# A change to a kernel

A Trainium2 kernel in raw Bass. Each change is traced through the code before it is run; then its result is given, and at the end why.

## The inputs

The reference program's inputs, by name, type and shape:

~~~text
x: float32 [12500, 64]
src: int32 [212500]
dst: int32 [212500]
edge_attr_64: float32 [212500, 64]
edge_weight: float32 [212500]
L0_gnn_Wf1: float32 [64, 64]
L0_gnn_bf1: float32 [64]
L0_gnn_Wf2: float32 [64, 64]
L0_gnn_bf2: float32 [64]
L0_gnn_Wl: float32 [64, 64]
L0_gnn_bl: float32 [64]
L0_gnn_gamma: float32 [64]
L0_gnn_beta: float32 [64]
L1_gnn_W1: float32 [64, 64]
L1_gnn_b1: float32 [64]
L1_gnn_W2: float32 [64, 64]
L1_gnn_b2: float32 [64]
~~~

## The kernel

This version passes the check below. Parts that the changes do not touch are left out, as marked.

~~~python
from contextlib import ExitStack
import concourse.bass as bass
from concourse import mybir
F32 = mybir.dt.float32
BF16 = mybir.dt.bfloat16
I32 = mybir.dt.int32
ALU = mybir.AluOpType
ACT = mybir.ActivationFunctionType
AX = mybir.AxisListType
P = 128
D = 64
T = 8
S = 4
# ... lines 14 to 20 left out
FAR = float(1 << 20)
CAPT = 18
CAP = CAPT * P
KEEP = 15 * P
STRIDE = CAP + T
RW = 3 * D + 4
RUN = 26
EXTRA = 30
# ... lines 29 to 39 left out
def program(nc, n_nodes, n_edges, x, x_t, src, dst, dst_next, dst_rows, firsts, group_dst, ew, rbf, w, out, wxh_rows, x1_rows, sorted_rows, q_block_row,
            seed_rows, rel_rows, region_rows, run_rows, key_rows, part_rows):
    NB, NBP, NG, NQ = sizes(n_nodes, n_edges)
    NT = NG * T
# ... lines 44 to 52 left out
    with ctx:
# ... lines 54 to 109 left out
        edges_space = sb("edges_space", [P, 11 * NT // 2])
        src_i, dst_i = (edges_space[:, k * NT:(k + 1) * NT].bitcast(I32) for k in range(2))
        ew_s = edges_space[:, 2 * NT:3 * NT]
        hi_s, lo_s, hi_d, lo_d, far = (
            edges_space[:, 3 * NT + k * (NT // 2):3 * NT + (k + 1) * (NT // 2)].bitcast(BF16) for k in range(5))
        meta_f = edges_space[:, 0:2 * NT].rearrange("p (n k) -> p n k", k=2)
        meta_b = edges_space[:, 0:2 * NT].bitcast(BF16).rearrange("p (n k) -> p n k", k=4)
        start_f = edges_space[:, 3 * NT + NT // 2:3 * NT + 3 * (NT // 2)]
        moved = edges_space[:, 2 * NT:2 * NT + NT // 2].bitcast(BF16)
        octet_blocks = edges_space[:, 2 * NT + NT // 2:2 * NT + NT // 2 + NG].bitcast(BF16).rearrange("p (g k) -> p g k", k=2)
# ... lines 120 to 125 left out
        node_iota = sb("node_iota", [P, 2])
        node_iota_i = sb("node_iota_i", [P, 2], I32)
        iota = sb("iota", [P, 2 * P], BF16)
        iota_rep = sb("iota_rep", [P, P, RUN], BF16)
        block_iota = sb("block_iota", [P, NB, T], BF16)
# ... lines 131 to 133 left out
        node_1, block_row, extra_row, flag_f, low, high, bad = (scalars[:, k:k + 1] for k in range(7))
        ident_b = sb("ident_b", [P, P], BF16)
        ones = sb("ones", [P, P], BF16)
        ones_f = sb("ones_f", [P, P])
        tri = sb("tri", [P, P], BF16)
        not_tri = sb("not_tri", [P, P], BF16)
# ... lines 140 to 180 left out
        below = spaces[0][:, NT:2 * NT]
        dst_rows_i = spaces[0][:, NT:NT + GH * T * P].bitcast(I32)
        FZ = (CAP - KEEP) // P * RW // 2
# ... lines 184 to 198 left out
            def step(ins):
                ins.then_inc(s, 1)
                n[0] += 1
                e.wait_ge(s, n[0])
# ... lines 203 to 212 left out
        def counting(layer, hi):
# ... lines 214 to 224 left out
            def vector(e):
# ... lines 226 to 232 left out
                with e.Fori(0, NG // (2 * HG)) as i:
                    for u in range(2):
                        e.wait_ge(c_mm[u], i + 1)
                        for n, of, to in ((NA, eighth, eighth_of), (8, place, place_of)):
                            tiles_ = of[:, bass.ds(i * (2 * HG * T) + u * HG * T, HG * T)]
                            last = e.tensor_tensor(
                                to[u][:, :, :, :],
                                tiles_.rearrange("p (g t) -> p g t", t=T).unsqueeze(2).broadcast_to([P, HG, n, T]),
                                iota[:, 0:n].unsqueeze(1).unsqueeze(3).broadcast_to([P, HG, n, T]), ALU.is_equal)
# ... lines 242 to 247 left out
                step(e.tensor_scalar(at_block, iota[0:M, 0:T], row_f[0:M, 0:1], None, ALU.is_equal))
                step(e.tensor_tensor(pair.rearrange("p (b t) -> p b t", t=T),
                                     ps_cnt[0:M, 0:8 * T].rearrange("p (b t) -> p b t", t=T),
                                     at_block[:, None, :].broadcast_to([M, 8, T]), ALU.mult))
                step(e.tensor_reduce(at_block, pair.rearrange("p (b t) -> p b t", t=T), AX.X, ALU.add))
                step(e.tensor_scalar(block_of, iota[0:M, 0:NA], row_f[0:M, 1:2], None, ALU.is_equal))
                step(e.tensor_tensor(spread.rearrange("p (a b) -> p a b", b=8),
                                     block_of.unsqueeze(2).broadcast_to([M, NA, 8]),
                                     at_block[:, None, :].broadcast_to([M, NA, 8]), ALU.mult))
                e.wait_ge(c_tot, 2)
                step(e.tensor_copy(cnt[0][:, :], ps_rank[:, 0:NB]))
                step(e.tensor_scalar(cnt[0][:, :], cnt[0][:, :], float(ROWS_Q - 1), None, ALU.add))
# ... lines 260 to 271 left out
                step(e.tensor_tensor(
                    q_cmp[:, :, :], a[:, None, :].broadcast_to([P, QC, NB]),
                    q_num[:, :].unsqueeze(2).broadcast_to([P, QC, NB]), ALU.is_le))
                step(e.tensor_reduce(q_blk[:, :], q_cmp[:, :, :], AX.X, ALU.add))
                step(e.tensor_copy(q_blk_i[:, :], q_blk[:, :]))
                step(e.tensor_tensor(b[:, :], a[:, :], cnt[0][:, :], ALU.subtract))
                step(e.tensor_scalar(run[:, :], b[:, :], float(ROWS_Q), None, ALU.mult))
# ... lines 279 to 298 left out
                    e.dma_start(q_block_row[0, :].rearrange("(c p) -> p c", p=P), q_blk_i[:, :]).then_inc(c_dma, 16)
                e.wait_ge(c_dma, 16)
                e.dma_start(q_row[:, :], q_block_row).then_inc(c_dma2, 16)
                e.wait_ge(c_dma2, 16)
            return vector, tensor, scalar
        first = stage_sems(1)
        s_const, s_in, s_x, s_zero, s_fill, s_d, s_pool, s_meta, s_ends, s_rel, s_bad, s_sum, s_keys, s_rep = (
            first(f"s_{k}") for k in ("const", "in", "x", "zero", "fill", "d", "pool", "meta", "ends", "rel", "bad", "sum", "keys",
                                      "rep"))
        w_f, w_b, w_add, w_hi, w_r1, w_mid, w_lo = (
            first(f"wxh_{k}") for k in ("f", "b", "add", "hi", "r1", "mid", "lo"))
        w_parts, r_out = first("wxh_parts"), first("rel_out")
        WX = 4
        w_ld = [first(f"wxh_ld{u}") for u in range(WX)]
        ps_wxh = [ps_f, ps_x]
        wxh_rest = [f_s[:, :, :], rest[:, :].rearrange("p (t d) -> p t d", d=D)]
        x_by_feature = [in_t[:, :], hid_t[:, :], *(window[:, u * T * P:(u + 1) * T * P].bitcast(F32) for u in range(2))]
        wxh_f = agg[:, :, :]
        fill = sorted_rows.rearrange("(c p r) w -> c p (r w)", p=P, r=FR)
        GN = NBP // T
        def set_up():
            memsets = ((ident, 0.0), (ident_b, 0.0), (ones, 1.0), (ones_f, 1.0), (zeros, 0.0), (shift, 0.0),
                       (eps, 1e-5), (sorted_i, 0), (local_i, 0), (near_i, 0))
            made = 3 + len(memsets) + 1
            with nc.Block() as block:
                @block.gpsimd
                def _(e):
                    e.iota(iota_i, pattern=[[1, 2 * P]], base=0, channel_multiplier=0).then_inc(s_pool, 1)
                    e.iota(node_iota_i[:, :], pattern=[[P, 2]], base=0, channel_multiplier=1).then_inc(s_pool, 1)
                    e.iota(q_num_i[:, :], pattern=[[P, QC]], base=0, channel_multiplier=1).then_inc(s_pool, 1)
                    for t, v in memsets:
                        e.memset(t[:, :], v).then_inc(s_pool, 1)
                    e.memset(before8[:, :, :], 1.0).then_inc(s_pool, 1)
                    e.wait_ge(s_pool, made)
                    for t in (ident, ident_b):
                        e.affine_select(out=t[:, :], in_=t[:, :], compare_op=ALU.not_equal, fill=1.0,
                                        base=0, pattern=[[-1, P]], channel_multiplier=1).then_inc(s_const, 1)
                    e.affine_select(out=shift[:, :], in_=shift[:, :], compare_op=ALU.not_equal, fill=1.0,
                                    base=EXTRA, pattern=[[-1, P]], channel_multiplier=1).then_inc(s_const, 1)
                    e.affine_select(out=tri[:, :], in_=ones[:, :], compare_op=ALU.is_gt, fill=0.0,
                                    base=0, pattern=[[1, P]], channel_multiplier=-1).then_inc(s_const, 1)
                    e.affine_select(out=before8[:, :, :], in_=before8[:, :, :], compare_op=ALU.is_gt, fill=0.0,
                                    base=0, pattern=[[1, T], [-1, T]], channel_multiplier=0).then_inc(s_const, 1)
                @block.sync
                def _(e):
                    e.dma_start(dst_rows_i[0:GP, :], dst_rows).then_inc(s_rel, 16)
                    e.dma_start(firsts_i[0:GP, :], firsts).then_inc(s_rel, 16)
                    e.dma_start(group_dst_i[:, :], group_dst.broadcast_to([P, 2 * NG])).then_inc(s_ends, 16)
                    for t, a in ((src_i, src), (dst_i, dst), (next_i, dst_next), (ew_s, ew)):
                        e.dma_start(t[:, :], a).then_inc(s_in, 16)
                    e.dma_start(xs[:, :, :], x.rearrange("(b p) d -> p b d", p=P)).then_inc(s_x, 16)
                    e.wait_ge(s_zero, 1)
                    regions = region_rows[0:(NB - 1) * STRIDE, :].rearrange("(b r) w -> b r w", r=STRIDE)[:, KEEP:CAP, :]
                    e.dma_start(regions.rearrange("b (p k) w -> p b (k w)", p=P),
                                fill_zeros[:, None, :].broadcast_to([P, NB - 1, FZ])).then_inc(s_fill, 16)
                    e.dma_start(region_rows[(NB - 1) * STRIDE:(NB - 1) * STRIDE + CAP, :].rearrange("(p c k) w -> p c (k w)", p=P, k=FZ // (RW // 2)),
                                fill_zeros[:, None, :].broadcast_to([P, CAPT // (FZ // (RW // 2)), FZ])).then_inc(s_fill, 16)
                    e.dma_start(run_rows[NB * CAP:NB * CAP + TAIL, :], fill_zeros[0:TAIL, 0:SW // 2].bitcast(BF16)).then_inc(s_fill, 16)
                    for g in range(GN):
                        e.wait_ge(w_lo, g + 1)
                        e.dma_start(part_rows[g * T * P:(g + 1) * T * P, :].rearrange("(b p) w -> p b w", p=P),
                                    wxh[:, g * T:(g + 1) * T, :, :].rearrange("p b c d -> p b (c d)")).then_inc(w_parts, 16)
                    e.wait_ge(s_fill, 48)
                    e.wait_ge(s_x, 16)
                    e.wait_ge(w_parts, 16 * GN)
                @block.scalar
                def _(e):
                    for k, a in w.items():
                        e.dma_start(wts[k][:, :], a).then_inc(w_b, 16)
                    def load(g):
                        if g >= WX:
                            e.wait_ge(w_f, g - WX + 1)
                        e.dma_start(x_by_feature[g % WX], x_t[g * P:(g + 1) * P, :]).then_inc(w_ld[g % WX], 16)
                    def high_part(g):
                        e.wait_ge(w_add, g + 1)
                        e.copy(wxh[:, g * T:(g + 1) * T, 0, :], wxh_f[:, g * T:(g + 1) * T, :]).then_inc(w_hi, 1)
                    def middle_part(g):
                        e.wait_ge(w_r1, g + 1)
                        e.copy(wxh[:, g * T:(g + 1) * T, 1, :], wxh_rest[g % 2]).then_inc(w_mid, 1)
                    for g in range(WX):
# ... lines 379 to 388 stand in the diff
                            load(g + WX)
# ... lines 390 to 398 stand in the diff
                    def products(g):
                        e.wait_ge(w_ld[g % WX], 16 * (g // WX + 1))
                        if g >= 2:
                            e.wait_ge(w_add, g - 1)
                        for k in range(T // 2):
                            last = e.matmul(ps_wxh[g % 2][:, k * P:(k + 1) * P], x_by_feature[g % WX][:, k * P:(k + 1) * P],
                                            wts["wl"][:, :], start=True, stop=True)
                        last.then_inc(w_f, 1)
                    products(0)
                    products(1)
                    e.wait_ge(s_const, 5)
                    e.wait_ge(s_bad, 1)
                    e.matmul(ps_h[:, P:2 * P], ones_f[:, :], diag[:, :], start=True, stop=True).then_inc(s_sum, 1)
                    for g in range(2, GN):
                        products(g)
                @block.vector
                def _(e):
                    e.memset(fill_zeros, 0.0).then_inc(s_zero, 1)
                    step = stepper(e, s_d)
                    e.wait_ge(s_pool, made)
                    step(e.tensor_copy(iota[:, :], iota_i))
                    step(e.tensor_copy(q_num[:, :], q_num_i[:, :]))
                    step(e.tensor_copy(node_iota[:, :], node_iota_i[:, :]))
                    e.wait_ge(s_ends, 16)
                    first, spread = (t[:, :] for t in group_ends)
                    step(e.tensor_copy(first, group_dst_i[:, 0:NG]))
                    step(e.tensor_copy(spread, group_dst_i[:, NG:2 * NG]))
                    step(e.tensor_tensor(spread, spread, first, ALU.subtract))
                    step(e.tensor_reduce(high, spread, AX.X, ALU.max))
                    step(e.tensor_scalar(flag_f, high, P - 0.5, None, ALU.is_lt))
                    step(e.tensor_scalar(first, first, float((NB - 1) * P), None, ALU.min))
                    step(e.tensor_copy(base_i[:, :], first))
                    e.wait_ge(s_rel, 32)
                    step(e.tensor_scalar(firsts_f[0:GP, :], firsts_i[0:GP, :], float((NB - 1) * P), None, ALU.min))
                    for h in range(GH):
                        group = slice(h * T * P, (h + 1) * T * P)
                        last = e.tensor_scalar(rel[0:GP, group], dst_rows_i[0:GP, group], firsts_f[0:GP, h:h + 1], None, ALU.subtract)
                    last.then_inc(s_rel, 1)
                    e.wait_ge(s_in, 64)
                    for a, hi, lo in ((src_i, hi_s, lo_s), (dst_i, hi_d, lo_d)):
                        step(e.tensor_scalar(shifted, a[:, :], 7, None, ALU.logical_shift_right))
                        step(e.tensor_copy(hi[:, :], shifted))
                        step(e.tensor_scalar(shifted, a[:, :], P - 1, None, ALU.bitwise_and))
                        step(e.tensor_copy(lo[:, :], shifted))
                    step(e.tensor_tensor(below, next_i, dst_i, ALU.is_lt))
                    e.sem_inc(s_keys, 1)
                    step(e.tensor_reduce(bad, below, AX.X, ALU.add))
                    e.wait_ge(s_const, 5)
                    e.tensor_scalar(diag[:, :], ident[:, :], bad, None, ALU.mult).then_inc(s_bad, 1)
                    def add(g):
                        e.wait_ge(w_f, g + 1)
                        e.tensor_tensor(wxh_f[:, g * T:(g + 1) * T, :], ps_wxh[g % 2].rearrange("p (t d) -> p t d", d=D),
                                        wts["bl"][:, None, :].broadcast_to([P, T, D]), ALU.add).then_inc(w_add, 1)
                    def rest_part(g):
                        blocks = slice(g * T, (g + 1) * T)
                        e.wait_ge(w_hi, g + 1)
                        if g >= 2:
                            e.wait_ge(w_lo, g - 1)
                        e.tensor_tensor(wxh_rest[g % 2], wxh_f[:, blocks, :], wxh[:, blocks, 0, :], ALU.subtract).then_inc(w_r1, 1)
                    def low_part(g):
                        blocks = slice(g * T, (g + 1) * T)
                        e.wait_ge(w_mid, g + 1)
                        e.tensor_tensor(wxh[:, blocks, 2, :], wxh_rest[g % 2], wxh[:, blocks, 1, :], ALU.subtract).then_inc(w_lo, 1)
                    e.wait_ge(w_b, 16 * len(w))
                    for g in range(GN + 2):
                        if g < GN:
                            add(g)
                        if 0 <= g - 1 < GN:
                            rest_part(g - 1)
                        if 0 <= g - 2 < GN:
                            low_part(g - 2)
                    grouped = lambda a: a.rearrange("p (g t) -> p g t", t=T)
                    e.wait_ge(s_sum, 1)
                    step(e.tensor_reduce(low, ps_h[:, P:2 * P], AX.X, ALU.max))
                    step(e.scalar_tensor_tensor(out=sorted_i[:, :], in0=low, scalar=0.5, in1=flag_f,
                                                op0=ALU.is_lt, op1=ALU.mult))
                    step(e.tensor_scalar(far[:, :], hi_s[:, :], float(NB), FAR, ALU.is_ge, ALU.mult))
# ... lines 476 to 494 stand in the diff
                    step(e.memset(onehot[1][:, :, :], 0.0))
                    step(e.memset(ps_rank[:, NB * TQ:NB * (TQ + 1)], 0.0))
        def reload(layer):
            in_, d_, x_, u_ = (shared_sem(f"reload_{k}") for k in ("in", "d", "x", "u"))
            word = tmp_space[:, 0:NT].bitcast(I32)
            gate = only_if(flag_of(layer), False)
            with nc.Block() as block:
                @block.sync
                @gate
                def _(e):
                    for t, a in ((src_i, src), (dst_i, dst), (ew_s, ew)):
                        e.dma_start(t[:, :], a).then_inc(in_, 16)
                    e.wait_ge(in_, 48)
                    if layer == 0:
                        e.dma_start(wxh_rows.rearrange("(b p) d -> p b d", p=P), wxh_f).then_inc(x_, 16)
                        e.wait_ge(x_, 16)
                    if layer:
                        e.dma_start(x1_rows.rearrange("(b p) d -> p b d", p=P), x1[:, 0:NB, :]).then_inc(x_, 16)
                        e.wait_ge(x_, 16)
                @block.vector
                @gate
                def _(e):
                    step = stepper(e, d_)
                    e.wait_ge(in_, 48)
                    for a, hi, lo in ((src_i, hi_s, lo_s), (dst_i, hi_d, lo_d)):
                        step(e.tensor_scalar(word, a[:, :], 7, None, ALU.logical_shift_right))
                        step(e.tensor_copy(hi[:, :], word))
                        step(e.tensor_scalar(word, a[:, :], P - 1, None, ALU.bitwise_and))
                        step(e.tensor_copy(lo[:, :], word))
                    step(e.tensor_scalar(far[:, :], hi_s[:, :], float(NB), FAR, ALU.is_ge, ALU.mult))
                @block.scalar
                @gate
                def _(e):
                    if layer:
                        e.copy(agg[:, 0:NB, :], x1[:, 0:NB, :]).then_inc(u_, 1)
        def count_again(layer, hi):
            vector, tensor, scalar = counting(layer, hi)
            gate = only_if(flag_of(layer), False)
            with nc.Block() as block:
                block.vector(gate(vector))
                block.tensor(gate(tensor))
                block.scalar(gate(scalar))
        def messages(layer, hi, lo, idx, table):
            rows_, gathered_, rbf_ = (S, T, W), (S, T, D), (S, T * D)
            found = carve(layer, rows_, gathered_, rbf_)
            rows, gathered, rbf_s = found[0:S], found[S:2 * S], found[2 * S:3 * S]
            xg, sc = ([sem(f"m{layer}_{k}_{j}") for j in range(S)] for k in ("xg", "sc"))
            ld = [shared_sem(f"m_ld_{j}") for j in range(S)]
            pad = shared_sem("m_pad")
            gi, m, lo_w, oh, rk, bs, rn, ww, pr, pr2, c1, c2, c3, po, h1, si, f2, f1 = (
                shared_sem(f"m_{k}") for k in (
                    "gi", "m", "lo", "oh", "rk", "bs", "rn", "ww", "pr", "pr2", "c1", "c2", "c3", "po",
                    "h1", "si", "f2", "f1"))
            gate = only_if(flag_of(layer), False)
            passes = NG // S
            tiles = lambda i, j: bass.ds(i * (S * T) + j * T, T)
            def sync(e):
                r = rbf.rearrange("(b p) n -> b p n", p=P)
                with e.Fori(0, passes) as i:
                    for j in range(S):
                        e.wait_ge(h1, count_of(i, j, S))
                        own_part = slice(j % BATCH * T * D, (j % BATCH + 1) * T * D)
                        e.dma_start(rbf_s[j], r[bass.ds(i * (S // BATCH) + j // BATCH, 1), :, own_part]
                                    .rearrange("b p n -> (b p) n")).then_inc(ld[j], 16)
            def scalar(e):
                with e.Fori(0, passes) as i:
                    for j in range(S):
                        e.wait_ge(sc[j], i * (16 * T) + 16 * T)
                        e.copy(rows[j][:, :, D], lo[:, tiles(i, j)]).then_inc(lo_w, 1)
                        if layer == 0:
                            e.wait_ge(f2, count_of(i, j, 1))
                            e.wait_ge(h1, count_of(i, j))
                            e.activation(hid_t[:, :], ps_h[:, :], ACT.Silu, bias=wts["bf1"][:, 0:1]).then_inc(si, 1)
                if layer == 0:
                    e.copy(agg[:, :, :], xs[:, :, :])
            def tensor(e):
                with e.Fori(0, passes) as i:
                    for j in range(S):
                        e.wait_ge(rn, count_of(i, j, 1))
                        e.wait_ge(oh, count_of(i, j))
                        for t in range(T):
                            e.matmul(ps_rank[:, 0:NB], tri[:, :], onehot[j % 2][:, t, :],
                                     start=(t == 0), stop=(t == T - 1))
                        for t in range(T):
                            last = e.matmul(ps_cnt[:, 0:NB], ones[:, :], onehot[j % 2][:, t, :],
# ... lines 580 to 592 left out
            def vector(e):
                with e.Fori(0, passes) as i:
                    for j in range(S):
# ... lines 596 to 600 left out
                        e.tensor_tensor(onehot[j % 2][:, :, :], hi[:, at].unsqueeze(2).broadcast_to([P, T, NB]),
                                        iota[:, None, 0:NB].broadcast_to([P, T, NB]), ALU.is_equal).then_inc(oh, 1)
                        e.wait_ge(c3, count_of(i, j, 1))
                        e.tensor_tensor(same[:, :, :], hi[:, at].unsqueeze(2).broadcast_to([P, T, T]),
                                        hi[:, at].unsqueeze(1).broadcast_to([P, T, T]), ALU.is_equal).then_inc(c1, 1)
                        e.wait_ge(c1, count_of(i, j))
                        e.tensor_tensor(same[:, :, :], same[:, :, :], before8[:, :, :], ALU.mult).then_inc(c2, 1)
# ... lines 608 to 617 left out
                        e.tensor_tensor(masked[:, :, :], onehot[j % 2][:, :, :],
                                        base[:, None, :].broadcast_to([P, T, NB]), ALU.mult).then_inc(ww, 1)
# ... lines 620 to 635 left out
                        other = f_s[:, :, :] if layer == 0 else ew_s[:, at].unsqueeze(2).broadcast_to([P, T, D])
                        e.tensor_tensor(rows[j][:, :, 0:D], rows_in, other, ALU.mult).then_inc(m, 1)
# ... lines 638 to 692 left out
        def sorted_messages():
# ... lines 694 to 723 left out
            with nc.Block() as block:
# ... lines 725 to 749 left out
                def _(e):
                    seed(e, si, fe, hw, mw)
                    def hidden(i, j):
                        e.wait_ge(f2, count_of(i, j, 2))
                        e.wait_ge(h1, count_of(i, j))
                        e.activation(hid[j % 2][:, :], ps_hid[j % 2], ACT.Silu, bias=wts["bf1"][:, 0:1]).then_inc(si, 1)
                    def filters(i, j):
                        e.wait_ge(m, count_of(i, j, 2))
                        e.wait_ge(f2, count_of(i, j))
                        e.activation(filters_t[j % 2], ps_f[:, :], ACT.Identity, bias=wts["bf2_col"][:, 0:1]).then_inc(fe, 1)
                    def high_part(i, j):
                        e.wait_ge(sc[j], i * (16 * T) + 16 * T)
                        e.wait_ge(bk, count_of(i, j))
                        e.copy(rows_b[j][:, :, 0:D], msg).then_inc(hw, 1)
                    def middle_part(i, j):
                        e.wait_ge(r1, count_of(i, j))
                        e.copy(rows_b[j][:, :, D:2 * D], left).then_inc(mw, 1)
# ... lines 767 to 785 left out
                def _(e):
                    seed(e, rk, h1, f2, xw, bk)
                    empty = block_iota[:, :, :].rearrange("p n t -> p (n t)")[:, 0:PAIRS]
# ... lines 789 to 793 left out
                    def blocks(i, j):
                        e.wait_ge(ww, count_of(i, j, 1))
                        for t in range(0, T, TQ):
                            e.matmul(counts, not_tri[:, :], onehot_n((j + 1) % 2)[:, :, t:t + TQ], start=(t == 0), stop=False)
                        e.wait_ge(oh, count_of(i, j))
                        for t in range(0, T, TQ):
                            e.matmul(counts, tri[:, :], onehot_n(j % 2)[:, :, t:t + TQ], start=False, stop=(t + TQ == T))
# ... lines 801 to 804 left out
                        last = e.matmul(ps_pairs[0:NB, NB * TQ:PAIRS], block_of_octet[j % 2][:, 1, :], moved[:, tiles(i, j)],
# ... lines 806 to 844 left out
                    for t in range(0, T, TQ):
                        last = e.matmul(counts, not_tri[:, :], onehot_n((S - 1) % 2)[:, :, t:t + TQ],
# ... lines 847 to 851 left out
                def _(e):
                    seed(e, oh, ob, wi, c1, c2, c3, bs, ba, ww, pr, pr2, po, m, r1, lw, me)
                    def block_onehot(i, j):
                        e.wait_ge(rk, count_of(i, j, 1))
                        e.wait_ge(ww, count_of(i, j, 2))
                        e.tensor_tensor(onehot_n(j % 2), hi_s[:, tiles(i, j)].unsqueeze(1).broadcast_to([P, NB, T]),
                                        block_iota[:, :, :], ALU.is_equal).then_inc(oh, 1)
                        e.tensor_tensor(block_of_octet[j % 2][:, :, :], iota[:, None, 0:NB].broadcast_to([P, 2, NB]),
                                        octet_blocks[:, bass.ds(i * S + j, 1), :].rearrange("p g k -> p (g k)").unsqueeze(2)
                                        .broadcast_to([P, 2, NB]), ALU.is_equal).then_inc(ob, 1)
                    def node_window(i, j):
                        e.wait_ge(rl[j // BATCH], i * 16 + 16)
                        e.wait_ge(xw, count_of(i, j, 2))
                        e.tensor_scalar(window_t[:, j % 2, :], rel_of[j],
                                        node_iota[:, 0:1], None, ALU.is_equal).then_inc(wi, 1)
                    def earlier(i, j):
                        at = tiles(i, j)
                        e.wait_ge(c3, count_of(i, j, 1))
                        e.tensor_tensor(same[:, :, :], hi_s[:, at].unsqueeze(2).broadcast_to([P, T, T]),
                                        hi_s[:, at].unsqueeze(1).broadcast_to([P, T, T]), ALU.is_equal).then_inc(c1, 1)
                        e.wait_ge(sc[j], i * (16 * T) + 16 * T)
                        e.tensor_copy(rows_f[j][:, :, RW // 2 - 2:RW // 2], meta_f[:, at, :]).then_inc(me, 1)
                        e.wait_ge(c1, count_of(i, j))
                        e.tensor_tensor(same[:, :, :], same[:, :, :], before8[:, :, :], ALU.mult).then_inc(c2, 1)
                    def positions(i, j):
# ... lines 877 to 887 left out
                        e.tensor_tensor(masked_n, onehot_n(j % 2), base_ps.unsqueeze(2).broadcast_to([P, NB, T]),
                                        ALU.mult).then_inc(ww, 1)
# ... lines 890 to 895 left out
                        e.scalar_tensor_tensor(out=pos[j][:, :], in0=rank8[:, :], scalar=float(CAP), in1=start_f[:, tiles(i, j)],
                                               op0=ALU.min, op1=ALU.add).then_inc(po, 1)
                    def products(i, j):
# ... lines 899 to 901 left out
                        e.tensor_tensor(product, ps_x[:, :], filters_t[j % 2], ALU.mult).then_inc(m, 1)
                    def rest_part(i, j):
                        e.wait_ge(lw, count_of(i, j, 1))
                        e.wait_ge(hw, count_of(i, j))
                        e.tensor_tensor(left, msg, rows_b[j][:, :, 0:D], ALU.subtract).then_inc(r1, 1)
                    def low_part(i, j):
                        e.wait_ge(mw, count_of(i, j))
                        e.tensor_tensor(rows_b[j][:, :, 2 * D:3 * D], left, rows_b[j][:, :, D:2 * D],
                                        ALU.subtract).then_inc(lw, 1)
# ... lines 911 to 936 left out
                    step(e.tensor_scalar(flag_f, high, float(CAP) + 0.5, None, ALU.is_lt))
                    step(e.scalar_tensor_tensor(out=local_i[:, :], in0=low, scalar=float(KEEP) - 0.5, in1=flag_f,
                                                op0=ALU.is_gt, op1=ALU.mult))
# ... lines 940 to 964 left out
        valid = edges_space[:, KW + NB * CAPT + NB:KW + NB * CAPT + NB + NB * RUN // 2].bitcast(BF16).rearrange(
            "p (c r) -> p c r", r=RUN)
        spare = edges_space[:, KW + NB * CAPT + NB + NB * RUN // 2:11 * NT // 2]
        x1_parts = tmp_space[:, 0:NB * PARTS * D // 2].bitcast(BF16).rearrange("p (b c d) -> p b c d", c=PARTS, d=D)
        by_part = lambda ps: ps[:, 0:PARTS * D].rearrange("p (c d) -> p d c", c=PARTS)
        def region_sums():
# ... lines 971 to 985 left out
            chosen, not_past = (a[0:NB, b:b + NB * EXTRA].rearrange("p (c n) -> p c n", n=EXTRA)
# ... lines 987 to 1000 left out
            with nc.Block() as block:
# ... lines 1002 to 1004 left out
                def _(e):
                    for b in range(NB):
# ... lines 1007 to 1009 left out
                        e.dma_start(ring_f[b % R], region_rows[b * STRIDE:b * STRIDE + CAP, :].rearrange("(p t) w -> p (t w)", p=P)
# ... lines 1011 to 1013 left out
                def _(e):
                    for b in range(NB):
                        to = slice(b * CAPT, (b + 1) * CAPT)
                        e.wait_ge(ld[b % R], 16 * (b // R + 1))
                        e.copy(keys[:, :, to], ring_b[b % R][:, :, 3 * D:3 * D + 2].rearrange("p t k -> p k t")).then_inc(kc, 1)
                        e.copy(ew_k[:, to], ring_t[b % R][:, :, RW // 2 - 1]).then_inc(kd, 1)
                @block.tensor
                @gate
                def _(e):
                    for b in range(NB):
# ... lines 1024 to 1027 left out
                        if b == STARTS - 2:
                            e.wait_ge(d_, n_counts)
                            e.matmul(ps_rank[0:NB, 0:NB], tri[0:NB, 0:NB], extras_b, start=True, stop=True)
                            e.matmul(ps_cnt[:, 0:NB], ones[0:NB, :], extras_b, start=True, stop=True).then_inc(tot, 1)
                        if b == LOOKUP:
                            e.wait_ge(d_, n_starts)
                            e.matmul(ps_table[:, 0:2 * NB], zeros[0:NB, :], iota[0:NB, 0:2 * NB], start=True, stop=False)
                            for c in range(NB):
                                e.matmul(ps_table[0:EXTRA, 2 * c:2 * c + 2], chosen[:, c, :], firsts[:, c, :],
# ... lines 1037 to 1048 left out
                def _(e):
                    step = stepper(e, d_)
                    e.memset(keys[:, :, NB * CAPT:KW], 0.0)
                    def pair_counts():
                        step(e.tensor_reduce(by_octet, ps_pairs[0:NB, 0:NB * TQ].rearrange("p (n t) -> p n t", t=TQ), AX.X, ALU.add))
                        step(e.tensor_scalar(late, ps_pairs[0:NB, NB * TQ:PAIRS], -1.0, None, ALU.add))
                        step(e.tensor_tensor(late_blocks, block_iota[0:NB, :, :], late[:, None, :].broadcast_to([NB, NB, T]),
# ... lines 1056 to 1058 left out
                        step(e.tensor_scalar(late_counts, late_counts, -1.0, None, ALU.mult))
                    def counts():
# ... lines 1061 to 1069 left out
                        step(e.tensor_tensor(starts, a, pairs, ALU.subtract))
                        step(e.tensor_scalar(starts, starts, block_row[0:NB, :], None, ALU.add))
                        step(e.tensor_scalar(extras, pairs, (LEVELS + 1) * RUN + 0.5, 4.0 * EXTRA, ALU.is_gt, ALU.mult))
                        for k in range(LEVELS):
                            step(e.scalar_tensor_tensor(out=extras, in0=pairs, scalar=(k + 1) * RUN + 0.5, in1=extras,
                                                        op0=ALU.is_gt, op1=ALU.add))
                        step(e.tensor_copy(extras_b, extras))
                    def places_of_extras():
# ... lines 1078 to 1080 left out
                        step(e.tensor_scalar(near_i[:, :], high, EXTRA + 0.5, None, ALU.is_lt))
                        step(e.tensor_tensor(ends_, ranks, extras, ALU.add))
                        places_ = iota[0:NB, None, 0:EXTRA].broadcast_to([NB, NB, EXTRA])
                        step(e.tensor_tensor(chosen, places_, ranks.unsqueeze(2).broadcast_to([NB, NB, EXTRA]), ALU.is_ge))
                        step(e.tensor_tensor(not_past, places_, ends_.unsqueeze(2).broadcast_to([NB, NB, EXTRA]), ALU.is_lt))
                        step(e.tensor_tensor(chosen, chosen, not_past, ALU.mult))
                        step(e.tensor_copy(mains[:, :, 0], starts))
                        step(e.tensor_copy(mains[:, :, 1], pairs))
                        step(e.tensor_scalar(ranks, ranks, -1.0, float(RUN), ALU.add, ALU.mult))
                        step(e.tensor_tensor(firsts[:, :, 0], starts, ranks, ALU.subtract))
                        step(e.tensor_tensor(firsts[:, :, 1], pairs, ranks, ALU.add))
                    def lists():
                        e.wait_ge(tab, 1)
                        listed = ps_table[:, 0:2 * NB].rearrange("p (c k) -> p c k", k=2)
                        step(e.tensor_scalar(run_row, listed[:, :, 0], extra_row, None, ALU.add))
                        step(e.tensor_scalar(base[:, :], listed[:, :, 1], extra_row, None, ALU.subtract))
                        step(e.tensor_tensor(valid, iota[:, None, 0:RUN].broadcast_to([P, NB, RUN]),
                                             base[:, :].unsqueeze(2).broadcast_to([P, NB, RUN]), ALU.is_lt))
# ... lines 1099 to 1125 left out
        def split_x1():
# ... lines 1127 to 1134 left out
            with nc.Block() as block:
# ... lines 1136 to 1145 left out
                def _(e):
                    for k, (ps, a, b) in enumerate(halves):
                        e.wait_ge(kt, k + 1)
                        e.copy(across[:, a:b, :], ps[:, 0:(b - a) * (P // 2)].bitcast(BF16).rearrange("p (c q) -> p c q", q=P)
                               ).then_inc(ke, 1)
                    for c, at in enumerate(chunks):
                        e.copy(x1_parts[:, at, 0, :], x1[:, at, :]).then_inc(h_, 1)
                        if c:
                            e.wait_ge(r_, c)
                            e.copy(x1_parts[:, chunks[c - 1], 1, :], agg[:, chunks[c - 1], :]).then_inc(m_, 1)
                    e.wait_ge(r_, len(chunks))
                    e.copy(x1_parts[:, chunks[-1], 1, :], agg[:, chunks[-1], :]).then_inc(m_, 1)
                @block.gpsimd
                @gate
                def _(e):
                    for c, at in enumerate(chunks):
                        e.wait_ge(h_, c + 1)
                        e.tensor_tensor(agg[:, at, :], x1[:, at, :], x1_parts[:, at, 0, :], ALU.subtract).then_inc(r_, 1)
                @block.vector
                @gate
                def _(e):
                    for c, at in enumerate(chunks):
                        e.wait_ge(m_, c + 1)
                        e.tensor_tensor(x1_parts[:, at, 2, :], agg[:, at, :], x1_parts[:, at, 1, :], ALU.subtract).then_inc(l_, 1)
# ... lines 1170 to 1176 left out
        def source_rows():
# ... lines 1178 to 1180 left out
            key_bc = [spaces[1][:, u * (CAP // 2):(u + 1) * (CAP // 2)].bitcast(BF16) for u in range(KB)]
            at = KB * CAP // 2
# ... lines 1183 to 1198 left out
            with nc.Block() as block:
# ... lines 1200 to 1202 left out
                def _(e):
                    def load(b):
                        if b >= KB:
                            e.wait_ge(oh, 2 * (b - KB) + 2)
                        e.dma_start(key_bc[b % KB], key_rows[b * CAPT:(b + 1) * CAPT, :].rearrange("(o t) p -> o (t p)", o=1)
                                    .broadcast_to([P, CAP])).then_inc(ld[b % KB], 16)
                    for b in range(KB):
                        load(b)
                    for b in range(NB):
# ... lines 1212 to 1215 left out
                        e.dma_start(run_rows[b * CAP:(b + 1) * CAP, :].rearrange("(p t) w -> p (t w)", p=P),
# ... lines 1217 to 1221 left out
                def _(e):
                    def select(n):
# ... lines 1224 to 1227 left out
                        e.tensor_scalar(which[n % 2], key_bc[b % KB][:, (n % 2) * U * P:(n % 2 + 1) * U * P], node_1, None,
                                        ALU.is_equal).then_inc(oh, 1)
                    def multiply(n):
# ... lines 1231 to 1234 left out
                        e.tensor_tensor(msg[n % 2], ps_rows[n % 2],
                                        ew_k[:, n * U:(n + 1) * U].unsqueeze(2).broadcast_to([P, U, D]),
                                        ALU.mult).then_inc(m, 1)
                    def low_part(n):
                        e.wait_ge(mw, n + 1)
                        to = rows_b[n // 2 % OB][:, half(n), :]
                        e.tensor_tensor(to[:, :, 2 * D:3 * D], left[n % 3], to[:, :, D:2 * D], ALU.subtract).then_inc(lw, 1)
# ... lines 1242 to 1264 left out
                def _(e):
                    def high_part(n):
                        b = n // 2
                        if n % 2 == 0:
# ... lines 1269 to 1272 left out
                            e.copy(rows_b[b % OB][:, :, 3 * D], keys[:, 1, b * CAPT:(b + 1) * CAPT]).then_inc(dw, 1)
                        e.wait_ge(m, n + 1)
                        e.copy(rows_b[b % OB][:, half(n), 0:D], msg[n % 2]).then_inc(hw, 1)
                    def middle_part(n):
                        e.wait_ge(r1, n + 1)
                        e.copy(rows_b[n // 2 % OB][:, half(n), D:2 * D], left[n % 3]).then_inc(mw, 1)
# ... lines 1279 to 1285 left out
                def _(e):
                    e.memset(flat[:, 0:OB * CAPT * SW // 2], 0.0).then_inc(z_, 1)
                    for n in range(NU):
# ... lines 1289 to 1291 left out
                        e.tensor_tensor(left[n % 3], msg[n % 2], rows_b[n // 2 % OB][:, half(n), 0:D],
                                        ALU.subtract).then_inc(r1, 1)
        def run_sums():
            own = stage_sems(1)
            R = 5
            size = RUN * SW // 2
            at = P * RUN + RUN
# ... lines 1299 to 1301 left out
            half = P * RUN // 2
            places = [spaces[1][:, u * half:(u + 1) * half].bitcast(BF16).rearrange("p (n t) -> p n t", t=RUN)
                      for u in range(2)]
            place = [spaces[1][:, 2 * half + u * (RUN // 2):2 * half + (u + 1) * (RUN // 2)].bitcast(BF16) for u in range(2)]
# ... lines 1306 to 1309 left out
            with nc.Block() as block:
# ... lines 1311 to 1313 left out
                def _(e):
                    def gather(c):
# ... lines 1316 to 1318 left out
                        e.indirect_dma_start(
                            out=ring_d[c % R], out_offset=None, in_=run_rows,
                            in_offset=bass.IndirectOffsetOnAxis(ap=run_row[:, c:c + 1], axis=0),
                            bounds_check=NB * CAP, oob_is_err=False).then_inc(xg[c % R], 16)
# ... lines 1323 to 1331 left out
                def _(e):
# ... lines 1333 to 1336 left out
                    for c in range(NB):
# ... lines 1338 to 1340 left out
                        e.tensor_tensor(place[c % 2], ring_b[c % R][:, :, 3 * D], valid[:, c, :], ALU.mult).then_inc(pl, 1)
# ... lines 1342 to 1344 left out
                        e.tensor_tensor(places[c % 2], place[c % 2].unsqueeze(1).broadcast_to([P, P, RUN]),
# ... lines 1346 to 1351 left out
                def _(e):
                    for c in range(NB):
# ... lines 1354 to 1356 left out
                        for t in range(RUN):
                            last = e.matmul(ps_sum[c % 4][:, 0:PARTS * D], places[c % 2][:, :, t],
                                            ring_b[c % R][:, t, 0:PARTS * D], start=(t == 0), stop=(t == RUN - 1))
                        last.then_inc(mm, 1)
        def reduce_rows(layer):
# ... lines 1362 to 1386 left out
            with nc.Block() as block:
# ... lines 1388 to 1401 left out
                def _(e):
                    seed(e, p1, p2, ev, n=LOADS)
                    def first_part(i, u):
                        e.wait_ge(ld[u], i * 16 + 16)
                        e.wait_ge(mm, pair(i, 2 * u + 1, 2 * LOADS))
                        e.copy(parts[u][0], data[u]).then_inc(p1, 1)
                    def second_part(i, u):
                        e.wait_ge(r1, slot(i, u))
                        e.wait_ge(r1_v, slot(i, u))
                        e.copy(parts[u][1], left[u]).then_inc(p2, 1)
                    def take_sums(i, u):
                        e.wait_ge(ac, group(i, 4 * u + 3, 8))
                        e.wait_ge(mm, pair(i, 2 * u + 1))
                        e.copy(sums[u % 2], slot_sums(u)).then_inc(ev, 1)
# ... lines 1416 to 1431 left out
                def _(e):
                    seed(e, r1, n=LOADS)
                    seed(e, ac, n=4 * LOADS)
                    def first_part(i, u):
                        e.wait_ge(p3, slot(i, u, LOADS))
                        e.wait_ge(p1, slot(i, u))
                        e.tensor_tensor(left[u][:, pool_tiles, :], data[u][:, pool_tiles, :],
                                        parts[u][0][:, pool_tiles, :], ALU.subtract).then_inc(r1, 1)
# ... lines 1440 to 1477 left out
                def _(e):
                    seed(e, oh, n=2 * LOADS)
                    seed(e, p3, r1_v, n=LOADS)
                    def first_part(i, u):
                        e.wait_ge(p3, slot(i, u, LOADS))
                        e.wait_ge(p1, slot(i, u))
                        e.tensor_tensor(left[u][:, vector_tiles, :], data[u][:, vector_tiles, :],
                                        parts[u][0][:, vector_tiles, :], ALU.subtract).then_inc(r1_v, 1)
                    def rows_onehot(i, u, k):
                        e.wait_ge(mm, pair(i, 2 * u + k, 2))
                        place = q_rows[u][:, 2 * k:2 * k + 2, :, D:D + 1]
                        e.tensor_tensor(q_onehot[k],
                                        place.rearrange("p q t w -> p (q t) w").broadcast_to([P, 2 * TQ, P]),
                                        iota[:, None, 0:P].broadcast_to([P, 2 * TQ, P]), ALU.is_equal).then_inc(oh, 1)
                    def sums_of(i, u, ahead):
# ... lines 1493 to 1495 left out
                        e.tensor_tensor(parts[u][2], left[u], parts[u][1], ALU.subtract).then_inc(p3, 1)
# ... lines 1497 to 1505 left out
        def center(e, step, at):
# ... lines 1507 to 1509 left out
            step(e.tensor_scalar(mean, mean, 1.0 / D, None, ALU.mult))
            return e.tensor_tensor(a, a, mean.unsqueeze(2).broadcast_to([P, n, D]), ALU.subtract)
        def sum_squares(e, at):
            return e.tensor_reduce(stat[0][:, at], tmp[:, at, :], AX.X, ALU.add)
        def root(e, at):
            return e.activation(stat[1][:, at], stat[0][:, at], ACT.Sqrt, scale=1.0 / D, bias=eps[:, 0:1])
        def scale(e, step, to, at):
            step(e.reciprocal(stat[0][:, at], stat[1][:, at]))
            by = stat[0][:, at].unsqueeze(2).broadcast_to([P, at.stop - at.start, D])
            return e.tensor_tensor(to[:, at, :], agg[:, at, :], by, ALU.mult)
# ... lines 1520 to 1526 left out
        def node_update():
# ... lines 1528 to 1534 left out
            with nc.Block() as block:
# ... lines 1536 to 1577 left out
                def _(e):
                    step = stepper(e, g_)
                    for c, at in enumerate(chunks):
# ... lines 1581 to 1583 left out
                        step(e.tensor_tensor(a, a, bc(wts["gamma"], at), ALU.mult))
# ... lines 1585 to 1607 left out
        def node_mlp():
# ... lines 1609 to 1614 left out
            with nc.Block() as block:
# ... lines 1616 to 1661 left out
                def _(e):
                    def hidden(g):
# ... lines 1664 to 1668 left out
                        e.activation(hid_t[:, :], ps_h[:, :], ACT.Relu, bias=wts["b1"][:, 0:1]).then_inc(re, 1)
# ... lines 1670 to 1687 left out
        count_again(0, hi_s)
        messages(0, hi_s, lo_s, dst_i, wxh_rows)
# ... lines 1690 to 1697 left out
        count_again(1, hi_d)
        messages(1, hi_d, lo_d, src_i, x1_rows)
        reduce_rows(1)
        node_mlp()
def kernel(x, src, dst, edge_attr_64, edge_weight, L0_gnn_Wf1, L0_gnn_bf1, L0_gnn_Wf2, L0_gnn_bf2, L0_gnn_Wl,
# ... lines 1703 to 1708 left out
    NB, NBP, NG, NQ = sizes(n_nodes, n_edges)
# ... lines 1710 to 1763 left out
    run_rows = nc.dram_tensor("run_rows", (NB * CAP + TAIL, SW), BF16).ap()
# ... lines 1765 to 1771 left out
~~~

## The check

Each version is built for the chip and then run in the instruction-level simulator with its race detector on. The run must end, and the outputs must be finite and agree with the reference within bounds. A version can fail by a data race, a semaphore race, a deadlock, NaN or inf, wrong values, a read of memory that it has not written, or a refusal by the build. The simulator fills memory that was never written with NaN and refuses most reads of bytes that still belong to an earlier tile.

## Change 1, to the kernel above

~~~diff
--- before.py
+++ after.py
@@ -379,10 +379,6 @@
                         load(g)
                     e.wait_ge(s_rel, 33)
                     e.dma_start(rel_rows.rearrange("(q n) p -> q (n p)", n=GH * T), rel[0:GP, :]).then_inc(r_out, 16)
-                    e.wait_ge(s_keys, 1)
-                    e.activation(meta_b[:, :, 0], lo_s, ACT.Identity, bias=1.0).then_inc(s_meta, 1)
-                    e.activation(meta_b[:, :, 1], lo_d, ACT.Identity, bias=1.0).then_inc(s_meta, 1)
-                    e.copy(meta_f[:, :, 1], ew_s).then_inc(s_meta, 1)
                     for g in range(GN):
                         high_part(g)
                         if g + WX < GN:
@@ -390,9 +386,13 @@
                         if g:
                             middle_part(g - 1)
                     middle_part(GN - 1)
+                    e.wait_ge(s_keys, 1)
+                    e.copy(meta_f[:, :, 1], ew_s).then_inc(s_meta, 1)
+                    e.activation(meta_b[:, :, 0], lo_s, ACT.Identity, bias=1.0).then_inc(s_rep, 1)
+                    e.activation(meta_b[:, :, 1], lo_d, ACT.Identity, bias=1.0).then_inc(s_rep, 1)
                     e.copy(iota_rep[:, :, :], iota[:, 1:P + 1].unsqueeze(2).broadcast_to([P, P, RUN])).then_inc(s_rep, 1)
                     e.wait_ge(r_out, 16)
-                    e.wait_ge(s_rep, 1)
+                    e.wait_ge(s_rep, 3)
                 @block.tensor
                 def _(e):
                     e.wait_ge(w_b, 16 * len(w))
@@ -476,19 +476,20 @@
                     first_blocks = grouped(hi_d[:, :])[:, :, 0:1]
                     step(e.tensor_tensor(grouped(below), grouped(hi_d[:, :]), first_blocks.broadcast_to([P, NG, T]),
                                          ALU.not_equal))
-                    e.wait_ge(s_meta, 3)
+                    step(e.tensor_copy(block_iota[:, :, :], iota[:, 0:NB].unsqueeze(2).broadcast_to([P, NB, T])))
+                    step(e.tensor_tensor(not_tri[:, :], ones[:, :], tri[:, :], ALU.subtract))
+                    step(e.tensor_scalar(node_1, node_iota[:, 0:1], 1.0, None, ALU.add))
+                    step(e.tensor_scalar(block_row, node_iota[:, 0:1], float(CAP), None, ALU.mult))
+                    step(e.tensor_scalar(extra_row, node_iota[:, 0:1], float(EXTRA), float(RUN), ALU.is_lt, ALU.mult))
+                    step(e.tensor_tensor(extra_row, extra_row, node_iota[:, 0:1], ALU.mult))
+                    e.wait_ge(s_meta, 1)
                     step(e.scalar_tensor_tensor(out=moved, in0=hi_s, scalar=1.0, in1=below, op0=ALU.add, op1=ALU.mult))
                     last_blocks = grouped(hi_d[:, :])[:, :, T - 1:T]
                     step(e.tensor_copy(octet_blocks[:, :, 0:1], first_blocks))
                     step(e.scalar_tensor_tensor(out=octet_blocks[:, :, 1:2], in0=last_blocks, scalar=1.0,
                                                 in1=grouped(below)[:, :, T - 1:T], op0=ALU.add, op1=ALU.mult))
                     step(e.tensor_scalar(octet_blocks[:, :, 1:2], octet_blocks[:, :, 1:2], -1.0, None, ALU.add))
-                    step(e.tensor_copy(block_iota[:, :, :], iota[:, 0:NB].unsqueeze(2).broadcast_to([P, NB, T])))
-                    step(e.tensor_tensor(not_tri[:, :], ones[:, :], tri[:, :], ALU.subtract))
-                    step(e.tensor_scalar(node_1, node_iota[:, 0:1], 1.0, None, ALU.add))
-                    step(e.tensor_scalar(block_row, node_iota[:, 0:1], float(CAP), None, ALU.mult))
-                    step(e.tensor_scalar(extra_row, node_iota[:, 0:1], float(EXTRA), float(RUN), ALU.is_lt, ALU.mult))
-                    step(e.tensor_tensor(extra_row, extra_row, node_iota[:, 0:1], ALU.mult))
+                    e.wait_ge(s_rep, 1)
                     step(e.tensor_scalar(start_f, hi_s, float(NB), float(STRIDE), ALU.min, ALU.mult))
                     step(e.tensor_scalar(low, node_iota[:, 0:1], T / FAR, None, ALU.mult))
                     step(e.scalar_tensor_tensor(out=start_f, in0=far, scalar=low, in1=start_f, op0=ALU.mult, op1=ALU.add))
~~~

### Trace

1. Hunks in order.
 - Scalar, early: the `s_keys` wait, two activations into `meta_b` and the `ew_s` copy into `meta_f` leave their place before the `high_part` loop.
 - Scalar, late: after `middle_part(GN - 1)` come the `s_keys` wait, the copy (`s_meta`), two activations (`s_rep`) and the old `iota_rep` copy (`s_rep`). The final wait becomes `s_rep` 3.
 - Vector: six steps (`block_iota`, `not_tri`, `node_1`, `block_row`, two on `extra_row`) move ahead of the `s_meta` wait. That wait drops from 3 to 1, and `e.wait_ge(s_rep, 1)` appears before `start_f`.

2. Byte map of `edges_space`, in fp32 columns. `src_i` is 0..NT, `dst_i` NT..2NT, `ew_s` 2NT..3NT, `hi_s` 3..3.5NT, `lo_s` 3.5..4NT, `hi_d` 4..4.5NT, `lo_d` 4.5..5NT, `far` 5..5.5NT. `meta_f`/`meta_b` cover 0..2NT. `moved` is 2..2.5NT and `octet_blocks` starts at 2.5NT, both over `ew_s`. `start_f` ends at `3 * NT + 3 * (NT // 2)`, so it is 3.5..4.5NT, over `lo_s` and `hi_d`.

3. Can `moved` overwrite `ew_s` before the scalar has read it? The only increment of `s_meta` is now on `e.copy(meta_f[:, :, 1], ew_s)`. The vector waits for 1 and then writes `moved`, then `octet_blocks`. The increment is attached to the reading instruction, so `ew_s` is free by then.

4. Can `start_f` overwrite `lo_s` early? `s_rep` gets +1 from the `lo_s` activation, +1 from `lo_d`, +1 from `iota_rep`. The Trainium skill states that ScalarE is strict FIFO and that engine-attached updates fire on completion. All three increments come from this one queue, so value 1 means the `lo_s` read. Is `lo_d` still being read at that time a hazard? It is 4.5..5NT, outside `start_f`. The `hi_d` half is read only by vector steps on `first_blocks` and `last_blocks`, each followed by a stepper wait and all before `start_f`.

5. Do the late meta writes hit a live `src_i` or `dst_i`? The vector steps that extract hi and lo, and the `below` step reading `dst_i`, each wait for completion before `e.sem_inc(s_keys, 1)`. The scalar waits for `s_keys` 1 before any meta write. That wait also follows `e.wait_ge(s_in, 64)`, so `ew_s` has landed. Word 2n+1 goes to the copy and halves 0 and 1 of word 2n to the activations: disjoint.

6. Does moving the block behind the products loop make a cycle? For g=0, `high_part(0)` needs `w_add` 1, which the vector gives after `s_keys` and `s_bad`; neither needs the meta work. In a middle trip g, `load(g + WX)` waits on `w_f` g+1 from the tensor engine, and `middle_part(g - 1)` on `w_r1` g. At the end `middle_part(GN - 1)` needs `w_r1` GN, made by `rest_part(GN - 1)` in vector trip GN after `w_hi` GN, already given by the loop. The vector reaches its `s_meta` wait after its last `low_part`, needing `w_mid` GN, which the scalar issues first. `s_sum` comes from the tensor queue after `s_bad`. No wait points backwards.

7. Do the added delays leave a buffer exposed during the loop? `wxh`, `wxh_rest`, `agg` and `x_by_feature` do not name `edges_space`. `far` is written by the vector before the meta work, at 5..5.5NT, and `below` lies in `spaces[0]`; the late scalar instructions read neither.

8. The moved vector steps. `not_tri` reads `ones` and `tri`; `tri` is covered by the earlier `e.wait_ge(s_const, 5)`, `ones` by `s_pool`. `block_iota` reads `iota`, written by an early step. `node_1`, `block_row` and `extra_row` are separate scalar columns, and `node_iota` is ready. The second `extra_row` step reads the first after a stepper wait. `iota_rep` reads `iota` alongside `block_iota`: two reads. `low`, rewritten after the `start_f` step, was last needed by `sorted_i`.

9. Semaphore ends. `s_rep` totals 3 and the scalar waits for 3 before leaving the block, so both activations and `iota_rep` are complete for later stages. `s_meta` totals 1 and the vector waits for 1. The operand forms of the moved activations are the same instructions with the same shapes. How `stage_sems` resets them is in left-out lines; the counts are self-consistent.

10. Weighing: the riskiest new access is `start_f` over `lo_s` while the scalar may still be preparing metadata; `e.wait_ge(s_rep, 1)` with the `lo_s` activation as first increment closes it. Nothing found leads to a failure, so a pass is forecast.

Verdict before the run: it passes the check (chance of passing: 93 in 100).

### Result

The version passed the check. It also gave the right result on a Trainium2 chip.

## Why change 1 passed

A near version failed with a data race:

~~~text
RaceCondition: Single-core race (core 0)
WRITE(edges_space) without proper synchronization with prior op READ(edges_space) which is Activation instruction #55, but this WRITE is only synchronized with Activation instructions through #53.
Prior Instruction I-214 : ACT Activation out=[dt.bfloat16@edges_space_set:[[18304, 128], [4, 1664]]] in=[dt.bfloat16@edges_space_set+11648:[[18304, 128], [1, 1664]], 1, 1, 0] func=ActivationFunctionType.Identity  update:S[stage1_13]++1
[cut]
~~~

From that version to this one:

~~~diff
--- before.py
+++ after.py
@@ -483,7 +483,4 @@
                     step(e.tensor_scalar(extra_row, node_iota[:, 0:1], float(EXTRA), float(RUN), ALU.is_lt, ALU.mult))
                     step(e.tensor_tensor(extra_row, extra_row, node_iota[:, 0:1], ALU.mult))
-                    step(e.tensor_scalar(start_f, hi_s, float(NB), float(STRIDE), ALU.min, ALU.mult))
-                    step(e.tensor_scalar(low, node_iota[:, 0:1], T / FAR, None, ALU.mult))
-                    step(e.scalar_tensor_tensor(out=start_f, in0=far, scalar=low, in1=start_f, op0=ALU.mult, op1=ALU.add))
                     e.wait_ge(s_meta, 1)
                     step(e.scalar_tensor_tensor(out=moved, in0=hi_s, scalar=1.0, in1=below, op0=ALU.add, op1=ALU.mult))
@@ -493,4 +490,8 @@
                                                 in1=grouped(below)[:, :, T - 1:T], op0=ALU.add, op1=ALU.mult))
                     step(e.tensor_scalar(octet_blocks[:, :, 1:2], octet_blocks[:, :, 1:2], -1.0, None, ALU.add))
+                    e.wait_ge(s_rep, 1)
+                    step(e.tensor_scalar(start_f, hi_s, float(NB), float(STRIDE), ALU.min, ALU.mult))
+                    step(e.tensor_scalar(low, node_iota[:, 0:1], T / FAR, None, ALU.mult))
+                    step(e.scalar_tensor_tensor(out=start_f, in0=far, scalar=low, in1=start_f, op0=ALU.mult, op1=ALU.add))
                     step(e.memset(onehot[1][:, :, :], 0.0))
                     step(e.memset(ps_rank[:, NB * TQ:NB * (TQ + 1)], 0.0))
~~~

`start_f` runs from `3 * NT + NT // 2` to `3 * NT + 3 * (NT // 2)`, so it lies over `lo_s` and `hi_d`. The change lets the ScalarE read of `lo_s` happen late, after `middle_part(GN - 1)`, and `s_meta` now counts only the `ew_s` copy.

What keeps this right is `e.wait_ge(s_rep, 1)` before `start_f`. The first `s_rep` increment sits on the activation that reads `lo_s`. The Trainium skill's PSUM page calls the ScalarE queue strict FIFO and says engine-attached updates fire on completion.

The near version wrote `start_f` before `e.wait_ge(s_meta, 1)`, and its vector queue had no wait on `s_rep` here. The message's read starts at bf16 element 11648, which is 7 × 1664. That is `lo_s` with NT = 1664, and `S[stage1_13]` is `s_rep`. The write was synchronized only through Activation #53, while the read was #55. The deciding rule, a write must be ordered after the earlier read of the same bytes, comes from the message; the overlap comes from the code.

The near order also overwrote `hi_d` before the `octet_blocks` steps read `first_blocks` and `last_blocks`, which would likely give wrong values (not run). Here those steps precede `start_f`. `moved` and `octet_blocks`, over `ew_s`, are held by `e.wait_ge(s_meta, 1)`.

The trace in hindsight. The forecast was right. Step 4 decided it: `s_rep` value 1 means the `lo_s` read is done, and the `hi_d` readers come before `start_f`. Step 3 rightly closed `moved` over `ew_s`.

Step 7 is false in "`far` is written by the vector before the meta work": the `far` step follows `s_sum` and the last `low_part`, and nothing orders it with the late scalar work, which waits for `s_keys` and `w_r1`. It is harmless because `far` is at 5..5.5NT, outside 0..2NT, and the meta sources are not written by it.

Step 7's claim on `wxh`, `agg` and `x_by_feature` rests partly on left-out declarations, as does step 9 on `stage_sems`. The pass settles both for the simulator.

When readers of an aliased buffer move later and their increments are split over two semaphores, map each overwriting tile to column ranges and check that the wait before each write covers the instruction that reads those bytes, and that same-engine readers come first, with a wait or an explicit drain before the write.
